# A change to a kernel

A Trainium2 kernel in Tile. Each change is traced through the code before it is run; then its result is given, and at the end why.

## The inputs

From the reference program:

~~~python
kernel_name = 'mk_cond_resid_d1_seqx_r4_586c96'
~~~

The reference program's inputs, by name, type and shape:

~~~text
x: float32 [128, 64, 1024]
cond_512: float32 [128, 128]
L0_cond_weights: float32 [4, 64, 64, 3]
L0_cond_biases: float32 [4, 64]
L0_cond_mod_w: float32 [4, 64, 128]
L0_cond_mod_b: float32 [4, 64]
~~~

## The kernel

This version passes the check below. Parts that the changes do not touch are left out, as marked.

~~~python
from contextlib import ExitStack
import concourse.bass as bass
import concourse.tile as tile
from concourse import mybir
from concourse._compat import with_exitstack
F32 = mybir.dt.float32
AF = mybir.ActivationFunctionType
ALU = mybir.AluOpType
PSUM = bass.MemoryType.PSUM
NL = 4
C = 64
K = 3
EPS = 1e-8
SCALE = 1.0 / float((C * K**2) ** 0.5)
BLUR2 = [x / 32.0 for x in (1.0, 6.0, 15.0, 20.0, 15.0, 6.0, 1.0)]
@with_exitstack
def kernel_body(
    ctx: ExitStack,
    tc: tile.TileContext,
    x: bass.AP,
    x_ends: bass.AP,
    params_s: bass.AP,
# ... lines 23 to 25 left out
):
    nc = tc.nc
    NP, P, NXC = x.shape
    B = 2 * NP
    NQ = B // 4
    HB = B // 2
    NT = 9
    T, Bo = slice(0, C), slice(C, P)
    HALF = (T, Bo)
    nc_v, nc_a, nc_g = nc.vector, nc.scalar, nc.gpsimd
    ctx.enter_context(tc.manual_schedule())
    const = ctx.enter_context(tc.tile_pool(name="const", bufs=1))
    setup = ctx.enter_context(tc.tile_pool(name="setup", bufs=2))
    wd_pool = ctx.enter_context(tc.tile_pool(name="wd_pool", bufs=4))
    s_pool = ctx.enter_context(tc.tile_pool(name="s_pool", bufs=4))
    r_pool = ctx.enter_context(tc.tile_pool(name="r_pool", bufs=2))
    wf_pool = ctx.enter_context(tc.tile_pool(name="wf_pool", bufs=3))
    tpool = ctx.enter_context(tc.tile_pool(name="tpool", bufs=2))
    mpool = ctx.enter_context(tc.tile_pool(name="mpool", bufs=1))
    gpool = ctx.enter_context(tc.tile_pool(name="gpool", bufs=1))
    opool = ctx.enter_context(tc.tile_pool(name="opool", bufs=2))
    ps_conv = ctx.enter_context(tc.tile_pool(name="ps_conv", bufs=2, space=PSUM))
    ps_w = ctx.enter_context(tc.tile_pool(name="ps_w", bufs=1, space=PSUM))
    ps_y = ctx.enter_context(tc.tile_pool(name="ps_y", bufs=1, space=PSUM))
    NM = 2 * C
    N1 = 16
    PS = NM + N1 + 2 * NL
    par_s = const.tile([P, PS + NM + B - N1], F32, name="par_s")
    KC = K * C
    par = const.tile([P, 8 * KC + C], F32, name="par")
# ... lines 56 to 66 left out
    def mwT(l):
        at = C * (l - 2) if l >= 2 else PS + C * l
        return par_s[:, at : at + C]
    def styT(bs):
        at = NM if bs.stop <= N1 else PS + NM - N1
        return par_s[:, at + bs.start : at + bs.stop]
    def weights(at):
        return par[:, at : at + KC].rearrange("i (k o) -> i k o", k=K)
    w1r, idn = weights(KC), par[:, 2 * KC : 2 * KC + C]
    wio = {2: weights(0), 3: weights(cuts[1]), 0: weights(cuts[2]), 1: weights(cuts[2] + KC)}
    woi = {2: weights(cuts[1] + KC), 0: weights(cuts[2] + 2 * KC), 1: weights(cuts[2] + 3 * KC)}
    NX = 2
    PL = NXC // 3
    Xs = [const.tile([P, 2, NXC], F32, name=f"X{i}") for i in range(NX)]
    def load(q, planes=slice(0, 3)):
        if q < NQ:
            at = slice(planes.start * PL, planes.stop * PL)
            for c in range(2):
                nc.sync.dma_start(Xs[q % NX][:, c, at], x[2 * q + c, :, at])
    one = const.tile([P, 1], F32, name="one")
    eps = const.tile([P, 1], F32, name="eps")
    Z = const.tile([P, 384], F32, name="Z")
    E = const.tile([P, NT, C], F32, name="E")
    w1s = const.tile([P, K + 1, K, C], F32, name="w1s")
# ... lines 91 to 96 left out
    Xe = const.tile([P, B, 8], F32, name="Xe")
    def unit(pool, name):
        if pool is ps_w:
            return [pool.tile([P, 512], F32, tag=f"u{r}", name=f"{name}_{r}") for r in range(2)]
        t = pool.tile([P, 2, 512], F32, tag="u", name=name)
        return [t[:, r, :] for r in range(2)]
    NB = 340
    Y = ps_y.tile([P, 2, 512], F32, name="Y")
    def zeros_to_y(sets, n, start=True):
        for i in range(sets):
            rows = HALF[i % 2]
            for cols in HALF:
                nc.tensor.matmul(
                    Y[cols, i % 2, :n],
                    Z[rows, :C],
                    Z[rows, :n],
                    start=start,
                    stop=True,
                    skip_group_check=not start,
                )
    sc, ssq, var, dm, nw = (
        const.tile([P, NL, B], F32, name=n) for n in ("sc", "ssq", "var", "dm", "nw")
    )
    wsq = const.tile([P, NL, K, C], F32, name="wsq")
    q2 = const.tile([P, NL, C], F32, name="q2")
    mbs = const.tile([P, NL], F32, name="mbs")
    def by_layer(ps, bs):
        n = bs.stop - bs.start
        return ps[:, : NL * n].rearrange("c (l b) -> c l b", l=NL)
    def mod_matmul(bs, ps, ls=range(NL)):
        for l in ls:
            for cols in HALF:
                nc.tensor.matmul(
                    by_layer(ps, bs)[cols, l], mwT(l), styT(bs), start=True, stop=True
                )
    def mod_scale(bs, src, ls):
        m = mbs[:, ls, None].to_broadcast([P, ls.stop - ls.start, bs.stop - bs.start])
        nc_v.scalar_tensor_tensor(
            sc[:, ls, bs], by_layer(src, bs)[:, ls], SCALE, m, op0=ALU.mult, op1=ALU.add
        )
    def mod_by_layer(bs, src, dst, f):
        for l in range(NL):
            nc_a.activation(
                dst[:, l, bs], by_layer(src, bs)[:, l], f, bias=mbs[:, l : l + 1], scale=SCALE
            )
    def mod_square(bs, ls=slice(0, NL)):
        nc_v.tensor_mul(ssq[:, ls, bs], sc[:, ls, bs], sc[:, ls, bs])
    def q2_sum(ls):
        nc_v.tensor_add(q2[T, ls], wsq[T, ls, 0, :], wsq[T, ls, 1, :])
        nc_v.tensor_add(q2[T, ls], q2[T, ls], wsq[T, ls, 2, :])
    def var_matmul(bs, ps, ls=range(NL), start=True):
        for l in ls:
            first = start if isinstance(start, bool) else l == start[0]
            for cols in HALF:
                nc.tensor.matmul(
                    by_layer(ps, bs)[cols, l],
                    q2[T, l, :],
                    ssq[T, l, bs],
                    start=first,
                    stop=True,
                    skip_group_check=not first,
                )
    def var_root(bs, src, ls=slice(0, NL), dst=None, eng=nc_a):
        src = by_layer(src, bs)[:, ls]
        dst = dm[:, ls, bs] if dst is None else dst
        nc_a.activation(dst, src, AF.Abs_reciprocal_sqrt, bias=eps)
        if eng is nc_a:
            nc_a.activation(var[:, ls, bs], src, AF.Identity, bias=eps)
        else:
            eng.tensor_scalar(var[:, ls, bs], src, EPS, None, op0=ALU.add)
    d2 = const.tile([P, 16], F32, name="d2")
    n2 = const.tile([P, 16], F32, name="n2")
    def newton(v, y, n):
        nc_v.tensor_mul(n, y, v)
        nc_v.scalar_tensor_tensor(n, n, -0.5, y, op0=ALU.mult, op1=ALU.mult)
        nc_v.scalar_tensor_tensor(y, n, 1.5, y, op0=ALU.add, op1=ALU.mult)
    def first_inverse(bs, src):
        var_root(bs, src, slice(2, 3), d2[:, None], nc_v)
        newton(var[:, 2, bs], d2, n2)
    def var_newton(bs, ls=slice(0, NL)):
        newton(var[:, ls, bs], dm[:, ls, bs], nw[:, ls, bs])
    ALT, ODD, DOWN = slice(0, 4, 2), slice(1, 4, 2), (slice(3, 4), slice(1, 2))
    tA, tB, tC, t0, t0b, t0c, t3, td, tb = (
        const.tile([P, NQ, 2], F32, name=n) for n in ("tA", "tB", "tC", "t0", "t0b", "t0c", "t3", "td", "tb")
    )
    def table(eng, t, bs, upper, lower, src, mul):
        qs = slice(bs.start // 4, bs.stop // 4)
        for rows, sel in ((T, upper), (Bo, lower)):
            sel = sel if isinstance(sel, tuple) else (sel,)
            n = 2 // len(sel)
            for i, s in enumerate(sel):
                v = src.rearrange("c (q s) -> c q s", s=4)[rows, :, s]
                dst = t[rows, qs, n * i : n * (i + 1)]
                if isinstance(mul, float):
                    eng.tensor_scalar_mul(dst, v, mul)
                else:
                    m = mul.rearrange("c (q s) -> c q s", s=4)[rows, :, s]
                    eng.tensor_mul(dst, v, m)
    def table_A(bs, d):
        table(nc_v, tA, bs, slice(0, 4, 3), slice(1, 3), sc[:, 3, bs], d)
    def table_B(bs):
        table(nc_g, tB, bs, ALT, DOWN, sc[:, 2, bs], sc[:, 1, bs])
    def table_0(bs):
        table(nc_g, t0, bs, ALT, ODD, sc[:, 0, bs], 1.0)
    def table_0_kinds():
        for t, f in ((t0b, 1.0 / 3.0), (t0c, -2.0)):
            nc_g.tensor_scalar_mul(t, t0, f)
    def table_C(bs, eng=nc_g):
        table(eng, tC, bs, slice(0, 2), slice(2, 4), dm[:, 1, bs], dm[:, 0, bs])
    def table_3(bs):
        table(nc_g, t3, bs, ALT, ODD, dm[:, 3, bs], var[:, 3, bs])
        table(nc_g, td, bs, slice(0, 2), slice(2, 4), dm[:, 3, bs], 1.0)
    def table_b(bs):
        table(nc_g, tb, bs, slice(0, 2), slice(2, 4), oc[:, bs], 1.0)
    def blur_scale(ks):
        for i in ks:
            nc_a.activation(w1s[:, i], w1r, AF.Copy, scale=BLUR2[i])
    def blur_matmul(ps, ks):
        n = len(BLUR2)
        plan = [[], []]
        for b in range(n):
            for r, (lo, hi) in enumerate(((0, 5), (5, NT))):
                i, j = max(lo, b), min(hi, b + K)
                if i < j:
                    plan[r].append((b, i, j, lo))
        plan[1].reverse()
        for k in ks:
            for r, rows in enumerate(HALF):
                if k >= len(plan[r]):
                    continue
                b, i, j, lo = plan[r][k]
                for cols in HALF:
                    nc.tensor.matmul(
                        ps[r][cols, C * (i - lo) : C * (j - lo)],
                        idn[rows],
                        w1s[rows, min(b, n - 1 - b), i - b : j - b],
                        start=False,
                        stop=(k == len(plan[r]) - 1),
                        skip_group_check=True,
                    )
    def blur_copy(ps, engs):
        for r, (i, j) in enumerate(((0, 5), (5, NT))):
            dst, src = E[:, i:j].rearrange("c e i -> c (e i)"), ps[r][:, : (j - i) * C]
            if engs[r] is nc_a:
                nc_a.copy(dst, src)
            else:
                engs[r].tensor_copy(dst, src)
    w3 = wio[3]
    Wq = {}
    chain = {}
    def scaled_copy(eng, dst, src, f):
        if eng is nc_a:
            nc_a.activation(dst, src, AF.Copy, scale=f)
        else:
            eng.tensor_scalar(dst, src, f, None, op0=ALU.mult)
    w3x = const.tile([P, 5, C], F32, name="w3x")
    w2n = const.tile([P, 2, C], F32, name="w2n")
    En = const.tile([P, 4, C], F32, name="En")
    def split_weights():
        nc_g.tensor_copy(w3x[:, :K], w3)
        nc_g.tensor_add(w3x[:, K:], w3[:, : K - 1], w3[:, 1:])
        nc_g.tensor_add(w2n, woi[2][:, : K - 1], woi[2][:, 1:])
        nc_g.tensor_scalar_mul(w2n, w2n, -1.0)
    def negated_taps():
        nc_g.tensor_scalar_mul(En, E[:, 1:8:2], -1.0)
    DIRECT = 3
    def scale3(q, engs=(nc_a, nc_a)):
        wd = []
        src = w3 if q < DIRECT else w3x
        n = src.shape[1]
        for j in range(2):
            t = wd_pool.tile([P, 5, C], F32, tag="wd", name=f"wd{q}_{j}")
            scaled_copy(engs[j], t[:, :n], src, tA[:, q, j : j + 1])
            wd.append(t)
        chain[q] = wd
    def tap_matmul(ps, wd, at, n, weight, taps, first=False, last=False):
        for r, rows in enumerate(HALF):
            for c, cols in enumerate(HALF):
                nc.tensor.matmul(
                    ps[r][cols, at * C : (at + n) * C],
                    weight[rows],
                    wd[c if r == 0 else 1 - c][rows, taps],
                    start=first,
                    stop=last,
                    skip_group_check=True,
                )
    def s_tiles(q):
        t = s_pool.tile([P, 2, 8, C], F32, tag="S", name=f"S{q}")
        return [t[:, r] for r in range(2)], t
    def flat(t):
        return t.rearrange("c a o -> c (a o)")
    EVEN = slice(0, K, 2)
    plain = set()
    def stage1(q, pool=None, engs=(nc_a, nc_a), between=None):
        wd = chain[q]
        ps = unit(pool or ps_w, f"psS{q}")
        plain.add(q)
        for k in range(K):
            tap_matmul(ps, wd, k, K, woi[2][:, k, :], slice(0, K), first=k == 0, last=k == K - 1)
        if between:
            between()
        st, _ = s_tiles(q)
        for r in range(2):
            scaled_copy(engs[r], flat(st[r][:, 2:7]), ps[r][:, : 5 * C], tB[:, q, r : r + 1])
        chain[q] = st
        return ps
    def stage1_a(q, ps=None):
        ps = ps or unit(ps_w, f"psS{q}")
        wd = chain[q]
        tap_matmul(ps, wd, 3, 2, woi[2][:, 0, :], EVEN, first=True)
        tap_matmul(ps, wd, 4, 2, woi[2][:, 2, :], EVEN)
        tap_matmul(ps, wd, 2, 1, woi[2][:, 1, :], slice(1, 2))
        st, t = s_tiles(q)
        for r in range(2):
            src = ps[r][:, 2 * C : 6 * C].rearrange("c (a o) -> c a o", o=C)
            scaled_copy(nc_a, st[r][:, 0:7:2], src, tB[:, q, r : r + 1])
        chain[q] = wd, ps, st, t
    def stage1_b(q, eng=nc_v):
        wd, ps, st, t = chain[q]
        tap_matmul(ps, wd, 3, 1, w2n[:, 0, :], slice(3, 4))
        tap_matmul(ps, wd, 5, 1, w2n[:, 1, :], slice(4, 5), last=True)
        for r in range(2):
            at = slice(3, 6, 1 if eng is nc_v else 2)
            sums = blocks(ps, at)[r]
            n = sums.shape[1]
            p1 = st[r][:, 0:1, :].to_broadcast([P, n, C])
            nc_v.scalar_tensor_tensor(
                st[r][:, at, :], sums, tB[:, q, r : r + 1], p1, op0=ALU.mult, op1=ALU.add
            )
        if eng is not nc_v:
            eng.tensor_add(t[:, :, 4], t[:, :, 4], t[:, :, 0])
        chain[q] = st
        whole[q] = t
    SHARED = 5, 6
    pshare = const.tile([P, 2, 2, C], F32, name="pshare")
    whole, shared_ps = {}, {}
    later = wsq.rearrange("c l k o -> c (l k) o")
    Ed, Wd = later[:, :6], later[:, 6:8]
    def tap_differences():
        d = Ed[:, :4].rearrange("c (a b) o -> c a b o", a=2)
        for b in range(2):
            nc_g.tensor_sub(d[:, :, b], E[:, 4 * b : 4 * b + 5 : 4], E[:, 2:7:4])
        nc_g.tensor_sub(Ed[:, 4:], En[:, 1:4:2], En[:, 2:3].to_broadcast([P, 2, C]))
    def share_sums(q):
        t = whole[q]
        nc_v.tensor_add(t[:, :, 1:8:6], t[:, :, 2:4], t[:, :, 4:6])
    def chain_matmul(dst, weight, st, slots, last=False):
        for r, rows in enumerate(HALF):
            for c, cols in enumerate(HALF):
                nc.tensor.matmul(
                    dst[r][cols],
                    weight[rows],
                    st[c if r == 0 else 1 - c][rows, slots, :],
                    start=False,
                    stop=last,
                    skip_group_check=True,
                )
    def share(q, ps):
        p12, p34 = (blocks(ps, slice(i, i + 1)) for i in SHARED)
        chain_matmul(p12, E[:, 2], chain[q], slice(1, 2))
        chain_matmul(p34, E[:, 6], chain[q], slice(1, 2))
        chain_matmul(p34, En[:, 2], chain[q], slice(7, 8))
    def share_out(q, ps):
        for r, src in enumerate(blocks(ps, slice(SHARED[0], SHARED[1] + 1))):
            nc_a.copy(pshare[:, r], src)
    def share_copy(q):
        ps = unit(ps_w, f"psR{q}")
        for r in range(2):
            nc_a.copy(
                ps[r][:, 2 * C : 6 * C].rearrange("c (a b o) -> c a b o", a=2, b=2),
                pshare[:, r, :, None, :].to_broadcast([P, 2, 2, C]),
            )
        shared_ps[q] = ps
    def stage2_rest(q):
        ps = shared_ps.pop(q)
        block = lambda i, n=1: [b[:, (i + 1) * C : (i + 1 + n) * C] for b in ps]
        apart = [b[:, C : 5 * C].rearrange("c (a b o) -> c a b o", a=2, b=2)[:, :, 0] for b in ps]
        plan = (
            (block(5, 2), E[:, 8], slice(4, 7, 2)),
            (block(5), E[:, 6], slice(6, 7)),
            (block(5), En[:, 3], slice(5, 6)),
            (apart, E[:, 0], slice(2, 7, 4)),
            (block(1), Ed[:, 0], slice(4, 5)),
            (block(2), Ed[:, 1], slice(2, 3)),
            (block(3), E[:, 2], slice(6, 7)),
            (block(3), Ed[:, 2], slice(4, 5)),
            (block(4), Ed[:, 3], slice(2, 3)),
            (block(4), E[:, 4], slice(6, 7)),
            (block(1, 2), En[:, 0], slice(3, 6, 2)),
            (block(2), En[:, 1], slice(3, 4)),
            (block(3), Ed[:, 4], slice(5, 6)),
            (block(4), Ed[:, 5], slice(3, 4)),
        )
        for n, (dst, weight, slots) in enumerate(plan):
            chain_matmul(dst, weight, chain[q], slots, n == len(plan) - 1)
        return ps
    def stage2(q, pool=None, engs=(nc_a, nc_a), between=None):
        st = chain[q]
        shared = q in shared_ps
        ps = stage2_rest(q) if shared else unit(pool or ps_w, f"psR{q}")
        for n, e in enumerate(() if shared else (-2, -1, 0, 1, 2, 3, 4, 5, 6)):
            if e % 2 == 0:
                a, lo, m, w = slice(2, 7, 2), e // 2 + 1, 3, E[:, e + 2]
            else:
                a, lo, m = slice(3, 6, 2), (e + 3) // 2, 2
                w = E[:, e + 2] if q in plain else En[:, (e + 1) // 2]
            for r, rows in enumerate(HALF):
                for c, cols in enumerate(HALF):
                    src = st[c if r == 0 else 1 - c]
                    nc.tensor.matmul(
                        ps[r][cols, (lo + 1) * C : (lo + 1 + m) * C],
                        w[rows],
                        src[rows, a, :],
                        start=(n == 0),
                        stop=(n == 8),
                        skip_group_check=True,
                    )
        if between:
            between()
        t = r_pool.tile([P, 2, 10, C], F32, tag="R", name=f"R{q}")
# ... lines 417 to 420 left out
    TAPS = slice(0, 9, 3), slice(1, 9, 3), slice(2, 9, 3)
    def tap(kind, g):
        return K * g + kind
    def new_w(q):
        Wq[q] = (
            wf_pool.tile([P, 9, 2, C], F32, tag="Wf", name=f"Wf{q}"),
            wf_pool.tile([P, 3, K, 2, C], F32, tag="H", name=f"H{q}"),
        )
    def tap_shares():
        nc_g.tensor_sub(Wd[:, 0], woi[0][:, 0, :], woi[0][:, 1, :])
        nc_g.tensor_sub(Wd[:, 1], woi[0][:, 2, :], woi[0][:, 1, :])
    def blocks(ps, at):
        return [b.rearrange("c (a o) -> c a o", o=C)[:, at, :] for b in ps]
    def same_row(dst, weight, t, slots, first=False, last=False):
        for r, rows in enumerate(HALF):
            for c, cols in enumerate(HALF):
                nc.tensor.matmul(
                    dst[r][cols],
                    weight[rows],
                    t[rows, c, slots, :],
                    start=first,
                    stop=last,
                    skip_group_check=True,
                )
    def w_by_group(q, r):
        return Wq[q][0][:, :, r].rearrange("c (g k) o -> c g k o", k=K)
    def stage3_out(q, ps, kinds, engs=(nc_a, nc_a)):
        for r in range(2):
            n = len(kinds)
            src = ps[r][:, : n * K * C].rearrange("c (g k o) -> c g k o", k=n, o=C)
            dst = w_by_group(q, r)[:, :, kinds[0] : kinds[0] + n]
            scaled_copy(engs[r], dst, src, t0[:, q, r : r + 1])
    def r_sums(q, eng):
        t = chain[q]
        for r in (slice(0, 2),) if eng is nc_v else PAIR:
            eng.tensor_add(t[:, r, 7:10], t[:, r, 0:6:2], t[:, r, 1:7:2])
    shared_w = {}
    def stage3_b(q, ps, ahead):
        new_w(q)
        t = chain[q]
        plan = (
            (slice(3, 4), w0s[1][:, 2, :], slice(5, 6)),
            (slice(3, 4), w0s[1][:, 1, :], slice(6, 7)),
            (slice(4, 5), w0s[2][:, 2, :], slice(6, 7)),
            (slice(0, 3), woi[0][:, 1, :], slice(7, 10)),
        )
        for i, (at, weight, slots) in enumerate(plan):
            if ahead and i == len(plan) - 1:
                share(ahead, ps)
            same_row(blocks(ps, at), weight, t, slots, i == 0, i == len(plan) - 1)
        pw = shared_w[q] = unit(ps_w, f"psW{q}")
        same_row(blocks(pw, slice(0, 1)), woi[0][:, 0, :], t, slice(0, 1))
        for r in range(2):
            src = ps[r][:, : K * C].rearrange("c (a o) -> c a o", o=C)
# ... lines 475 to 480 left out
    def stage3_a(q):
        t, pw = chain[q], shared_w.pop(q)
        plan = (
            (slice(1, 6, 2), Wd[:, 0], slice(1, 6, 2)),
            (slice(2, 7, 2), Wd[:, 1], slice(0, 5, 2)),
            (slice(2, 7, 2), woi[0][:, 0, :], slice(2, 7, 2)),
            (slice(3, 6, 2), woi[0][:, 2, :], slice(1, 4, 2)),
        )
        for i, (at, weight, slots) in enumerate(plan):
# ... lines 490 to 494 left out
    def stage3(q, part, pool=None, engs=(nc_a, nc_a)):
        t = chain[q]
        ps = unit(pool or ps_w, f"psW{q}_{part}")
        if part == 0:
            new_w(q)
        kinds = ((0, 1), (2,))[part]
        n = 0
        for i, kind in enumerate(kinds):
            for k in range(K):
                gs = [g for g in range(K) if 0 <= K * g + kind - k < 7]
                lo, m = gs[0], len(gs)
                first = K * lo + kind - k
                n += 1
                step = len(kinds)
                at = slice(i + step * lo, i + step * (lo + m - 1) + 1, step)
                same_row(
                    blocks(ps, at),
                    w0s[kind][:, k, :],
                    t,
                    slice(first, first + K * (m - 1) + 1, K),
                    n == 1,
                    n == K * len(kinds),
                )
        stage3_out(q, ps, kinds, engs)
        return ps
    def identity(q):
        for r in range(2):
            nc_a.activation(x3[:, r], idn3, AF.Copy, scale=t3[:, q, r : r + 1])
    def residual(q, made):
        W = Wq[q][0]
        if made:
            v = W[:, tap(1, 1)]
            nc_v.tensor_add(v, v, x3)
            return
        for r in range(2):
            v = W[:, tap(1, 1), r, :]
            nc_v.scalar_tensor_tensor(v, idn3, t3[:, q, r : r + 1], v, op0=ALU.mult, op1=ALU.add)
    def sum_of(out, x, f, y, op=ALU.add):
        nc_v.scalar_tensor_tensor(out, x, f, y, op0=ALU.mult, op1=op)
    def taps(q):
        W, H_ = Wq[q]
        merged = (*(W[:, i] for i in TAPS), *(H_[:, i] for i in range(3)))
        return [t.rearrange("c g r o -> c g (r o)") for t in merged]
    def combine_a(q, made=False):
        chain.pop(q)
        a, b, c, h1, h2, h3 = taps(q)
        sum_of(h1, c, -2.0, a)
        residual(q, made)
        sum_of(h3, h1, 1.0 / 6.0, b)
    def combine_b(q, steps=range(3)):
        a, b, c, h1, h2, h3 = taps(q)
        plan = (h2, c, -0.5, a), (h1, b, -3.0, h2, ALU.subtract), (h2, h2, -1.0 / 3.0, b)
        for i in steps:
            sum_of(*plan[i])
    NJ = NB + 2
    Ts = {}
    Gs = {}
    A = {}
    SLOT = {0: ("T04", 0), 4: ("T04", 1), 1: ("T12", 0), 2: ("T12", 1), 3: ("T3", 0)}
    BOTH_PAIRS = slice(0, 2)
    PAIR = slice(0, 1), slice(1, 2)
    def plane(buf, i, pairs=BOTH_PAIRS):
        at = PL * (2 - i) if i < 3 else PL * 2 + 1
        return buf[:, pairs, at : at + NJ]
    def t_tile(q, tag):
        if (q, tag) not in Ts:
            Ts[q, tag] = tpool.tile([P, 2, 1 + (tag != "T3"), PL], F32, tag=tag, name=f"{tag}_{q}")
        return Ts[q, tag]
    def g_tile(q):
        if q not in Gs:
            Gs[q] = gpool.tile([P, 2, 3 * PL], F32, tag="G", name=f"G{q}")
        return Xs[q % NX], Gs[q]
    def in3(q, pairs=BOTH_PAIRS):
        if q < NQ:
            X, t = Xs[q % NX], t_tile(q, "T3")
            nc_v.tensor_sub(t[:, pairs, 0, :NJ], plane(X, 3, pairs), plane(X, 1, pairs))
    def in_g01(q, pairs=BOTH_PAIRS):
        if q < NQ:
            X, g = g_tile(q)
            sum_of(g[:, pairs, PL:], X[:, pairs, : 2 * PL], 0.5, X[:, pairs, PL:], ALU.subtract)
    def in_g2(q, pairs=BOTH_PAIRS):
        if q < NQ:
            X, g = g_tile(q)
            sum_of(plane(g, 2, pairs), plane(X, 3, pairs), 0.5, plane(X, 2, pairs), ALU.subtract)
    def in1(q, eng):
        if q < NQ:
            t, g = t_tile(q, "T12"), Gs[q]
            eng.tensor_add(t[:, :, 0, :NJ], plane(g, 2), plane(g, 1))
    def in2(q, eng):
        if q < NQ:
            t, g = t_tile(q, "T12"), Gs[q]
            eng.tensor_sub(t[:, :, 1, :NJ], plane(g, 2), plane(g, 1))
    def in04(q, pairs=BOTH_PAIRS):
        if q < NQ:
            t, g = t_tile(q, "T04"), Gs[q]
            a, b = g[:, pairs, :NJ], g[:, pairs, 2 * PL : 2 * PL + NJ]
            both = lambda v, step: bass.AP(
                v.tensor, v.offset, [*(list(d) for d in v.ap[:-1]), [step, 2], [1, NJ]]
            )
            nc_v.tensor_sub(t[:, pairs, :, :NJ], both(a, PL), both(b, 1))
    def product(q, m, ps, groups=range(K)):
        W, H_ = Wq[q]
        tag, i = SLOT[m]
        for g in groups:
            for s, rows in enumerate(HALF):
                for c, cols in enumerate(HALF):
# ... lines 601 to 604 left out
                    nc.tensor.matmul(
                        ps[s][cols, :NB],
                        w,
                        Ts[q, tag][rows, c, i, g : g + NB],
                        start=(g == 0 and m == 3),
                        stop=(g == K - 1),
                        skip_group_check=True,
                    )
    def m_tile(tag, q, bufs=1):
        return mpool.tile([P, 2, NB], F32, tag=tag, name=f"{tag}_{q}", bufs=bufs)
    m3c, y1w = {}, {}
    def parts(q):
        if isinstance(A[q], list):
            return [(slice(s, s + 1), A[q][s][:, None, :NB]) for s in range(2)]
        return [(slice(0, 2), A[q][:, :, :NB])]
    def banks(q):
        return A[q] if isinstance(A[q], list) else [A[q][:, s] for s in range(2)]
    Y_banks = [Y[:, s] for s in range(2)]
    def open_a(q):
        A[q] = ps_conv.tile([P, 2, 512], F32, tag="u", name=f"psA{q}")
        return banks(q)
    def conv3(q, pool=None):
        if pool:
            A[q] = unit(pool, f"psA{q}")
        elif q not in A:
            open_a(q)
        product(q, 3, banks(q))
    def copy_m3(q):
        m3c[q] = m_tile("m3", q)
        for s, a in parts(q):
            nc_a.copy(m3c[q][:, s], a)
    def conv1(q, *groups):
        product(q, 1, banks(q), groups or range(K))
    def sum1(q):
        y1w[q] = m_tile("y1", q, 2)
        for s, a in parts(q):
            sum_of(y1w[q][:, s], a, 2.0, m3c[q][:, s])
    def conv2(q, *groups):
        product(q, 2, banks(q), groups or range(K))
    def sum2(q, steps=(0, 1), wide=True):
        if 0 in steps:
            m3 = m3c.pop(q)
            whole = parts(q) if wide else [(s, a[:, :NB]) for s, a in enumerate(banks(q))]
            for s, a in whole:
                sum_of(Y[:, s, :NB], m3[:, s], 3.0, a)
        for s, a in parts(q) if 1 in steps else ():
            nc_v.tensor_sub(y1w[q][:, s], y1w[q][:, s], a)
    def conv4(q, *groups):
        product(q, 4, Y_banks, groups or range(K))
    def conv0(q, *groups):
        product(q, 0, banks(q), groups)
    os = {}
    def output(q, i, s, eng=nc_a):
        if q not in os:
            os[q] = opool.tile([P, 2, K, NB], F32, tag="o", name=f"o{q}")
        d3, add = td[:, q, s : s + 1], tb[:, q, s : s + 1]
        src = (banks(q)[s][:, :NB], y1w[q][:, s], Y[:, s, :NB])[i]
        dst = os[q][:, s, i]
        if eng is nc_a:
            nc_a.activation(dst, src, AF.Identity, bias=add, scale=d3)
        else:
            eng.tensor_scalar(dst, src, d3, add, op0=ALU.mult, op1=ALU.add)
    def store(q, s, planes=slice(0, K), queue=nc.sync):
        queue.dma_start(
            out[q, :, s, planes.start * NB : planes.stop * NB],
            os[q][:, s, planes].rearrange("c i j -> c (i j)"),
        )
    raw = const.tile([P, 512], F32, name="raw")
    WIDE = 6
    ends_ps = {}
    def slot(matmuls, n, ps, wide=WIDE):
        matmuls(ps)
        ends_ps[0] = ps, max(n, wide)
    def last(i, n, j):
        ps, w = ends_ps[0]
        return ps[i][:, : n * w].rearrange("c (b j) -> c b j", b=n)[:, :, :j]
    a1, b1s, c0f, c2f, Da, oc = (
        const.tile([P, B], F32, name=n) for n in ("a1", "b1s", "c0f", "c2f", "Da", "oc")
    )
    wsum = const.tile([P, 3, C], F32, name="wsum")
    cc = [const.tile([P, B], F32, name=f"cc{l}") for l in range(2)]
    def weight_sums(*layers):
        for i in layers:
            w = (woi[1], wio[2], wio[3])[i]
            nc_g.tensor_add(wsum[:, i, :], w[:, 0, :], w[:, 1, :])
            nc_g.tensor_add(wsum[:, i, :], wsum[:, i, :], w[:, 2, :])
    w0s = [woi[0]] + [const.tile([P, K, C], F32, name=f"w0s{i}") for i in range(2)]
    idn3 = const.tile([P, C], F32, name="idn3")
    x3 = const.tile([P, 2, C], F32, name="x3")
    def scaled_weights():
        for t, f in zip(w0s[1:], (1.0 / 3.0, -2.0)):
            nc_g.tensor_scalar_mul(t, woi[0], f)
        nc_g.tensor_scalar_mul(idn3, idn, 1.0 / 3.0)
    def vector_a1(bs):
        nc_g.tensor_mul(a1[:, bs], sc[:, 2, bs], sc[:, 1, bs])
    def vector_Da(bs):
        nc_g.tensor_mul(Da[:, bs], sc[:, 3, bs], dm[:, 2, bs])
    def with_bias(dst, v, l, bs):
        n = bs.stop - bs.start
        nc_g.tensor_mul(dst[:, bs], v[:, bs], bb[:, l : l + 1].to_broadcast([P, n]))
    def vector_c0(bs):
        with_bias(c0f, dm[:, 1], 0, bs)
    def vector_b1(bs):
        with_bias(b1s, sc[:, 2], 1, bs)
    def vector_c2(bs):
        with_bias(c2f, sc[:, 3], 2, bs)
    def const_matmul(l, bs, ps):
        src = c0f if l == 0 else cc[l - 1]
        for cols in HALF:
            nc.tensor.matmul(
                ps[cols, : bs.stop - bs.start], wsum[T, l, :], src[T, bs], start=True, stop=True
            )
    def const_of(l, bs):
        n = bs.stop - bs.start
        at = NB + 4 + l * n
        return Y[:, 0, at : at + n]
    def var_of(bs):
        return Y[:, 0, NB + 4 + 3 * (bs.stop - bs.start) :]
    def const_first(l, bs):
        src = c0f if l == 0 else cc[l - 1]
        for cols in HALF:
            nc.tensor.matmul(
                const_of(l, bs)[cols],
                wsum[T, l, :],
                src[T, bs],
                start=False,
                stop=True,
                skip_group_check=True,
            )
    def const_rest(l, bs, src):
        src = src[:, : bs.stop - bs.start]
        if l == 2:
            nc_v.tensor_mul(oc[:, bs], src, dm[:, 3, bs])
            nc_v.tensor_scalar(oc[:, bs], oc[:, bs], bb[:, 3:4], None, op0=ALU.add)
        else:
            add, f = ((b1s, 2.0), (c2f, 1.0))[l]
            nc_v.tensor_mul(cc[l][:, bs], src, (a1, Da)[l][:, bs])
            nc_v.scalar_tensor_tensor(
                cc[l][:, bs], add[:, bs], f, cc[l][:, bs], op0=ALU.mult, op1=ALU.add
            )
    Xm = const.tile([P, B, 8], F32, name="Xm")
    Xs0 = [Xm[:, :HB], Xm[:, HB:]]
    a0, c0, a2, c2 = (const.tile([P, HB], F32, name=n) for n in ("a0", "c0", "a2", "c2"))
    g1 = const.tile([P, 6, C], F32, name="g1")
    Ye = [const.tile([P, HB, 8], F32, name=f"Ye{s}") for s in range(2)]
    Ue = [const.tile([P, HB, 11], F32, name=f"Ue{s}") for s in range(2)]
    Ve = [const.tile([P, HB, 12], F32, name=f"Ve{s}") for s in range(2)]
    Oe = const.tile([P, B, 3], F32, name="Oe")
    def zeros():
        for t in Ye:
            nc_g.memset(t[:, :, 0:1], 0.0)
            nc_g.memset(t[:, :, 7:8], 0.0)
        for t in Ue:
            nc_g.memset(t[:, :, 0:1], 0.0)
            nc_g.memset(t[:, :, 10:11], 0.0)
        for t in Ve:
            nc_g.memset(t[:, :, 0:2], 0.0)
            nc_g.memset(t[:, :, 10:12], 0.0)
        nc_g.memset(g1, 0.0)
    def spread(t, n):
        return t[:, :, None].to_broadcast([P, t.shape[1], n])
    def blurred(g, src, k1, k3, part):
        for b, f in list(enumerate((k1, k3, k3, k1)))[2 * part : 2 * part + 2]:
            dst = g[:, b : b + K, :]
            nc_v.scalar_tensor_tensor(dst, src, f, dst, op0=ALU.mult, op1=ALU.add)
    def setup_x(h):
        bs = slice(h * HB, (h + 1) * HB)
        nc_v.tensor_tensor(Xm[:, bs], Xe[:, bs], spread(sc[:, 0, bs], 8), op=ALU.mult)
    def setup0():
        for rows, bs in ((T, slice(0, HB)), (Bo, slice(HB, B))):
            nc_v.tensor_mul(a0[rows], dm[rows, 1, bs], dm[rows, 0, bs])
            nc_v.tensor_copy(c0[rows], c0f[rows, bs])
    def setup1(part):
        blurred(g1, woi[1], 0.25, 0.75, part)
    def setup3():
        for rows, bs in ((T, slice(0, HB)), (Bo, slice(HB, B))):
            nc_v.tensor_copy(a2[rows], Da[rows, bs])
            nc_v.tensor_copy(c2[rows], c2f[rows, bs])
    def ends_matmul(ps, n, taps, weight, moving, wide=WIDE):
        for i in reversed(range(taps)):
# ... lines 785 to 787 left out
            for r, rows in enumerate(HALF):
                for c, cols in enumerate(HALF):
                    dst = ps[r][cols, : HB * w].rearrange("c (b j) -> c b j", j=w)
                    nc.tensor.matmul(
# ... lines 792 to 795 left out
                        stop=(i == 0),
                        skip_group_check=True,
                    )
    def ends0(ps):
        ends_matmul(
            ps, 6, K, lambda i, r, c: wio[0][:, i, :], lambda i, r, c, m: Xs0[c][:, :, i : i + m]
        )
    def rest0():
        for s in range(2):
            dst = Ye[s][:, :, 1:7]
            nc_v.tensor_tensor(dst, last(s, HB, 6), spread(a0, 6), op=ALU.mult)
    def add0(s):
        dst = Ye[s][:, :, 1:7]
        nc_v.tensor_tensor(dst, dst, spread(c0, 6), op=ALU.add)
    def ends1(part):
        n = 5 - part
        def weight(i, r, c):
            return g1[:, 2 * i + (part if c == 0 else 1 - part), :]
        def moving(i, r, c, m):
            col = 2 - i + (c + part if c else 0)
            return Ye[c][:, :, col : col + m]
        return lambda ps: ends_matmul(ps, n, K, weight, moving)
    def rest1(part):
        n = 5 - part
        for h in range(2):
            bs = slice(h * HB, (h + 1) * HB)
            dst = Ue[h][:, :, 1 + part : 10 : 2]
            nc_v.tensor_tensor(dst, last(h, HB, n), spread(a1[:, bs], n), op=ALU.mult)
    def rest1_bias(h):
        bs = slice(h * HB, (h + 1) * HB)
        dst = Ue[h][:, :, 1:10]
        nc_v.scalar_tensor_tensor(
            dst, spread(b1s[:, bs], 9), 2.0, dst, op0=ALU.mult, op1=ALU.add
        )
    def rest1_edges(h):
        bs = slice(h * HB, (h + 1) * HB)
        for rows, col in ((T, 1), (Bo, 9)):
            dst = Ue[h][rows, :, col]
            nc_v.scalar_tensor_tensor(
                dst, b1s[rows, bs], -0.25, dst, op0=ALU.mult, op1=ALU.add
            )
    def ends2(ps):
        ends_matmul(
            ps,
            8,
            K,
            lambda i, r, c: wio[2][:, i, :],
            lambda i, r, c, m: Ue[c][:, :, i + r : i + r + m],
        )
    def rest2():
        for s in range(2):
            dst = Ve[s][:, :, 2:10]
            nc_v.tensor_tensor(dst, last(s, HB, 8), spread(a2, 8), op=ALU.mult)
    def add2(s):
        dst = Ve[s][:, :, 2:10]
        nc_v.tensor_tensor(dst, dst, spread(c2, 8), op=ALU.add)
    def blur_side(s, part):
        at = (2 * s, 0, 0)[part]
        src = (Ve[s], Ue[s], Ve[s])[part][:, :, at : at + 10 - part]
        dst = (Ue[s], Ve[s], Ue[s])[part][:, :, : 9 - part]
        nc_v.tensor_tensor(dst, src[:, :, :-1], src[:, :, 1:], op=ALU.add)
    def ends3(ps):
        ends_matmul(
            ps,
            3,
            K,
            lambda i, r, c: wio[3][:, i, :],
            lambda i, r, c, m: Ue[c][:, :, i : i + 5 : 2],
            wide=3,
        )
    def rest3():
        for h in range(2):
            bs = slice(h * HB, (h + 1) * HB)
            nc_v.scalar_tensor_tensor(
                Oe[:, bs],
                last(h, HB, 3),
                0.125,
                spread(dm[:, 3, bs], 3),
                op0=ALU.mult,
                op1=ALU.mult,
            )
    def rest3_bias(half):
        rows, xs = ((T, slice(1, 4)), (Bo, slice(4, 7)))[half]
        nc_v.scalar_tensor_tensor(
            Oe[rows], Oe[rows], bb[rows, 3:4], Xe[rows, :, xs], op0=ALU.add, op1=ALU.add
        )
        nc.sync.dma_start(out_ends[rows], Oe[rows].rearrange("c b j -> c (b j)"))
    PART = slice(0, 16), slice(16, 32), slice(32, B)
    pm = [unit(ps_conv, f"psM{i}") for i in range(2)]
    BOTH = nc_a, nc_v
    LATER = slice(PART[0].stop, B)
    n_later = NL * (B - PART[0].stop)
    L2, L01, L3 = slice(2, 3), slice(0, 2), slice(3, 4)
    first = PART[0]
    psB = [Y[:, r] for r in range(2)]
    zeros_to_y(2, 384)
    zeros_to_y(2, 96, False)
    nc_v.tensor_scalar_mul(mbs, mb, SCALE)
    mod_matmul(first, pm[0][0], (2, 3))
    nc_a.activation(wsq[T, 2], wio[2][T], AF.Square)
    blur_scale(range(2))
    mod_matmul(first, pm[1][0], (0, 1))
    zeros_to_y(2, 128, False)
    mod_scale(first, pm[0][0], slice(2, 4))
    mod_square(first, L2)
    q2_sum(L2)
    var_matmul(first, pm[0][1], (2,))
    mod_scale(first, pm[1][0], L01)
    mod_square(first, L01)
    mod_square(first, L3)
    table_B(first)
    table_0(first)
    first_inverse(first, pm[0][1])
    blur_scale(range(2, 4))
    nc_a.activation(wsq[T, 3], wio[3][T], AF.Square)
    blur_matmul(psB, range(5))
    table_A(first, d2)
    scale3(0, BOTH)
    for l in range(2):
        nc_a.activation(wsq[T, l], wio[l][T], AF.Square)
    blur_copy(psB, (nc_a, nc_a))
    q2_sum(L3)
    q2_sum(L01)
    scaled_weights()
    weight_sums(0)
    def rest_of_var():
        var_matmul(first, pm[0][1], (0, 1, 3))
        mod_matmul(LATER, pm[1][1], (0, 1))
    stage1(0, None, BOTH, rest_of_var)
    in_g01(0, PAIR[0])
    scale3(1)
    scale3(2)
    def rest_of_scales():
        var_root(first, pm[0][1], eng=nc_v)
        var_newton(first)
        table_C(first, nc_v)
    stage2(0, None, BOTH, rest_of_scales)
    mod_matmul(LATER, pm[1][1], (2, 3))
    nc_a.copy(raw[:, :n_later], pm[1][1][:, :n_later])
    for of in (vector_c0, vector_a1, vector_b1, table_3, vector_Da, vector_c2):
        of(first)
    weight_sums(1, 2)
    stage1(1, ps_conv)
    in_g01(0, PAIR[1])
    in3(0)
    nc_v.memset(Xs[1][:, :, 0:1], 0.0)
    load(1)
    stage3(0, 0, None, BOTH)
    stage3(0, 1, ps_conv, BOTH)
    const_first(0, first)
    stage1(2)
    combine_a(0)
    const_rest(0, first, const_of(0, first))
    in_g2(0)
    load(NX)
    split_weights()
    in1(0, nc_v)
    combine_b(0)
    in2(0, nc_v)
    stage2(1, ps_conv)
    conv3(0)
    copy_m3(0)
    const_first(1, first)
    const_rest(1, first, const_of(1, first))
    in3(1)
    stage3(1, 0)
    mod_by_layer(LATER, raw, sc, AF.Identity)
    conv1(0)
    const_first(2, first)
    sum1(0)
    in04(0)
    const_rest(2, first, const_of(2, first))
    table_b(first)
    for of in (table_B, vector_a1, table_0, vector_b1, vector_c2):
        of(PART[1])
    negated_taps()
    stage3(1, 1)
    mod_by_layer(LATER, raw, ssq, AF.Square)
    scale3(3)
    conv2(0)
    REST = PART[2]
    SLOTS = {
        10: (ends0, 6, rest0),
        14: (ends1(0), 5, lambda: rest1(0)),
        15: (ends1(1), 4, lambda: rest1(1)),
        19: (ends2, 8, rest2),
    }
    def high(n):
        return Y[:, 1, NB + 4 : NB + 4 + n]
    SMALL = {
        1: (0, PART[1]),
        2: (1, PART[1]),
        3: (2, PART[1]),
        4: (0, REST),
        5: (1, REST),
        6: (2, REST),
    }
    def small(q):
        l, bs = SMALL[q]
        dst = high(bs.stop - bs.start)
        src = c0f if l == 0 else cc[l - 1]
        for cols in HALF:
            nc.tensor.matmul(
                dst[cols], wsum[T, l, :], src[T, bs], start=False, stop=True, skip_group_check=True
            )
    def small_rest(q):
        l, bs = SMALL[q]
        const_rest(l, bs, high(bs.stop - bs.start))
    def layers(i, j):
        return REST, slice(i, j)
    EXTRA = {
        (1, 1): lambda: (small_rest(1), tap_shares()),
        (2, 1): lambda: (small_rest(2), var_root(REST, Y[:, 0])),
        (2, 2): lambda: (table_B(REST), vector_a1(REST)),
        (3, 0): lambda: (var_newton(*layers(2, 3)), var_newton(*layers(0, 2))),
        (3, 1): lambda: (table_A(REST, dm[:, 2, REST]), small_rest(3)),
        (3, 2): lambda: (
            table_b(PART[1]),
            (table_0(REST), table_0_kinds()),
            vector_b1(REST),
            vector_c0(REST),
        ),
    }
    TABLES = {
        4: lambda: (table_C(REST), vector_c2(REST), vector_Da(REST), tap_differences()),
        5: lambda: table_3(REST),
        6: zeros,
    }
    SIDE = {
        4: lambda: var_newton(*layers(3, 4)),
        5: lambda: small_rest(4),
        6: lambda: small_rest(5),
        7: lambda: (small_rest(6), table_b(REST)),
        8: lambda: setup_x(0),
        9: lambda: setup_x(1),
        10: setup0,
        11: lambda: add0(0),
        12: lambda: add0(1),
        13: lambda: setup1(0),
        15: setup3,
        16: lambda: rest1_bias(0),
        17: lambda: rest1_bias(1),
        18: lambda: (rest1_edges(0), rest1_edges(1)),
        20: lambda: add2(0),
        21: lambda: add2(1),
        22: lambda: blur_side(0, 0),
        23: lambda: blur_side(1, 0),
        24: lambda: blur_side(0, 1),
        25: lambda: blur_side(1, 1),
        26: lambda: blur_side(0, 2),
        27: lambda: blur_side(1, 2),
    }
    LATE = {13: lambda: setup1(1)}
    def extra(*at):
        EXTRA.get(at, lambda: None)()
    def side(work, q):
        work.get(q, lambda: None)()
    AHEAD = 3
    FIRST = AHEAD + 1
    def sharing(q):
        return FIRST < q < NQ - 4
    def late(q):
        return AHEAD <= q < NQ - 2
    def outputs(q, i):
        for r in range(2):
            output(q, i, r)
            if late(q):
                store(q, r, slice(i, i + 1))
    def early_turn(q):
        n, c, s = q + 1, q + 2, q + 3 + (q >= AHEAD)
        twice = q == AHEAD
        if q == 1:
            nc.sync.dma_start(Xe, x_ends)
        stage2(c)
        sum2(q, wide=False)
        if q == 0:
            in_g01(n)
        if q == 1:
            in_g2(n)
            load(n + NX)
        combine_a(n)
        combine_b(n)
        if q == 0:
            in_g2(n)
            load(n + NX)
        conv4(q)
        if q == 0:
            var_matmul(PART[1], var_of(PART[1]), start=False)
            var_root(PART[1], var_of(PART[1]))
            var_newton(PART[1])
            table_A(PART[1], dm[:, 2, PART[1]])
            for of in (table_C, vector_c0, table_3, vector_Da):
                of(PART[1])
        if q < 2:
            in1(n, nc_v)
            in2(n, nc_v)
        for i in range(2):
            output(q, 2, i)
        if late(q):
            for i in range(2):
                store(q, i, slice(2, K))
        stage3(c, 0)
        conv3(n)
        copy_m3(n)
        extra(q, 0)
        if q in SMALL:
            l, bs = SMALL[q]
            nc_v.memset(high(bs.stop - bs.start), 0.0)
        in04(n)
        if q:
            in3(c)
        if q > 1:
            in_g01(c)
        stage3(c, 1)
        conv0(q, 0)
        if q in SMALL:
            small(q)
        if q == 2:
            var_matmul(REST, Y[:, 0], start=(0,))
        conv1(n, 0)
        if twice:
            stage1(s - 1)
        else:
            stage1_a(s)
        conv1(n, 1, 2)
        outputs(q, 1)
        if q > 1:
            in_g2(c)
            if not late(q):
                load(c + NX)
        extra(q, 1)
        sum1(n)
        if q == 0:
            in3(c)
        if q == 1:
            in_g01(c)
        conv0(q, 1)
        if twice:
            stage1_a(s)
        else:
            stage1_b(s, nc_g)
        conv0(q, 2)
        for i in range(2):
            output(q, 0, i)
        conv2(n, 0)
        if twice:
            stage1_b(s, nc_g)
        if q == 0:
            in_g01(c)
        if q == 1:
            in_g2(c)
            load(c + NX)
        if q:
            in1(c, nc_g)
            in2(c, nc_g)
        extra(q, 2)
        scale3(s + 1)
        if q == AHEAD - 1:
            scale3(s + 2)
        conv2(n, 1, 2)
        for i in range(2):
            store(q, i, slice(0, 1 if late(q) else K))
    def turn_of(q):
        n, c, s = q + 1, q + 2, q + 4
        entry = q == FIRST
        stage2(c)
        if not entry:
            identity(n)
            if s < NQ:
                scale3(s)
        if entry:
            sum2(q, wide=False)
            conv4(q)
            combine_a(n)
            r_sums(c, nc_v)
        else:
            conv2(q)
            r_sums(c, nc_g)
            sum2(q)
            in2(n, nc_g)
        side(TABLES, q)
        for i in range(3):
            load(c + 1, slice(i, i + 1))
        stage3_b(c, open_a(n), c + 1 if sharing(q) else 0)
        if entry:
            conv0(q, 0, 1)
        else:
            combine_a(n, True)
            conv4(q)
        stage3_a(c)
        combine_b(n)
        conv3(n)
        copy_m3(n)
        if entry:
            outputs(q, 2)
        else:
            conv0(q, 0)
        if s < NQ:
            stage1_a(s)
        if not entry:
            outputs(q, 2)
        in04(n)
        in_g2(c)
        if not entry:
            in_g01(c)
        side(SIDE, q)
        if q in SMALL:
            l, bs = SMALL[q]
            nc_v.memset(high(bs.stop - bs.start), 0.0)
        conv0(q, *((2,) if entry else (1, 2)))
        if entry:
            conv1(n, 0, 1)
            outputs(q, 1)
        if s < NQ:
            stage1_b(s)
        if sharing(q + 1):
            share_sums(s)
        if entry:
            in_g01(c)
        if sharing(q):
            share_copy(c + 1)
        if not entry:
            outputs(q, 1)
        outputs(q, 0)
        if q in SLOTS:
            matmuls, width, rest = SLOTS[q]
            conv1(n, 0, 1)
            slot(matmuls, width, Y_banks)
            rest()
        if s == NQ:
            slot(ends3, 3, unit(ps_w, "psE"), 3)
            rest3()
        if q in SMALL:
            small(q)
        conv1(n, *((2,) if entry or q in SLOTS else range(K)))
        sum1(n)
        in3(c)
        side(LATE, q)
        if s == NQ:
            in04(c)
        in1(c, nc_g)
    for q in range(FIRST):
        early_turn(q)
    for q in range(FIRST, NQ - 3):
        turn_of(q)
    q, n, c = NQ - 3, NQ - 2, NQ - 1
    stage2(c)
    conv2(q)
    in2(n, nc_g)
    stage3(c, 0)
    sum2(q, (0,), False)
    combine_a(n)
    sum2(q, (1,))
    conv4(q)
    combine_b(n)
    conv3(n)
    outputs(q, 2)
    copy_m3(n)
    in_g01(c)
    in_g2(c)
    in3(c)
    stage3(c, 1)
    conv0(q, 0)
    conv1(n)
    outputs(q, 1)
    sum1(n)
    combine_a(c)
    combine_b(c, (0,))
    conv0(q, 1, 2)
    outputs(q, 0)
    conv2(n)
    sum2(n, (0,), False)
    combine_b(c, (1,))
    in1(c, nc_v)
    sum2(n, (1,))
    combine_b(c, (2,))
    in2(c, nc_v)
    q, n = NQ - 2, NQ - 1
    conv3(n)
    copy_m3(n)
    conv4(q, 0, 1)
    for i in range(2):
        output(q, 1, i)
    conv1(n)
    sum1(n)
    conv4(q, 2)
    for i in range(2):
        output(q, 2, i)
        store(q, i, slice(1, K))
    in04(n, PAIR[0])
    in04(n, PAIR[1])
    rest3_bias(0)
    conv0(q, 0)
    conv2(n)
    conv0(q, 1, 2)
    sum2(n, wide=False)
    for i in range(2):
        output(q, 0, i)
        store(q, i, slice(0, 1))
    q = NQ - 1
    for i, queue in enumerate((nc.sync, nc_a)):
        output(q, 1, i, nc_v)
        store(q, i, slice(1, 2), queue)
    rest3_bias(1)
    conv4(q)
    for i, (eng, queue) in enumerate(zip(BOTH, (nc.sync, nc_a))):
        output(q, 2, i, eng)
        store(q, i, slice(2, K), queue)
    conv0(q, *range(K))
    for i, (eng, queue) in enumerate(zip(BOTH, (nc_a, nc.sync))):
        output(q, 0, i, eng)
        store(q, i, slice(0, 1), queue)
def kernel(x, cond_512, L0_cond_weights, L0_cond_biases, L0_cond_mod_w, L0_cond_mod_b):
    import numpy as np
    import concourse.bacc as bacc
    from concourse.bass_utils import run_bass_kernel_spmd
    x, cond, wts, bs, mw, mb = (
        np.asarray(a)
        for a in (x, cond_512, L0_cond_weights, L0_cond_biases, L0_cond_mod_w, L0_cond_mod_b)
    )
    B, _, L = x.shape
    zero = np.zeros_like(x[:, :, :1])
    ends = np.stack(
        [np.concatenate(e, 2) for e in ((zero, x[:, :, :7]), (x[:, :, L - 7 :], zero))]
    )
    NBL = 170
    PL = 2 * NBL + 4
# ... lines 1323 to 1364 left out
    for name, a in ins.items():
        a = np.ascontiguousarray(a)
        arrays[f"in_{name}"] = a
        args.append(
            nc.dram_tensor(f"in_{name}", a.shape, mybir.dt.from_np(a.dtype), kind="ExternalInput").ap()
        )
    for i, shape in enumerate(([B // 4, 2 * C, 2, 6 * NBL], [2 * C, B * 3])):
        args.append(nc.dram_tensor(f"out_{i}", shape, F32, kind="ExternalOutput").ap())
# ... lines 1373 to 1381 left out
~~~

## The check

Each version is built for the chip and then run in the instruction-level simulator with its race detector on. The run must end, and the outputs must be finite and agree with the reference within bounds. A version can fail by a data race, a semaphore race, a deadlock, NaN or inf, wrong values, a read of memory that it has not written, or a refusal by the build. The simulator fills memory that was never written with NaN and refuses most reads of bytes that still belong to an earlier tile. Tile gives a tile its slot at its first write; tiles of one tag take their slots in the order in which the code first writes them, while other ready work may be reordered; a deadlock over slots is found when the kernel is built.

## Change 1, to the kernel above

~~~diff
--- before.py
+++ after.py
@@ -249,14 +249,18 @@
             nc_a.activation(dst, src, AF.Copy, scale=f)
         else:
             eng.tensor_scalar(dst, src, f, None, op0=ALU.mult)
-    w3x = const.tile([P, 5, C], F32, name="w3x")
+    w3x = const.tile([P, 6, C], F32, name="w3x")
     w2n = const.tile([P, 2, C], F32, name="w2n")
     En = const.tile([P, 4, C], F32, name="En")
     def split_weights():
         nc_g.tensor_copy(w3x[:, :K], w3)
-        nc_g.tensor_add(w3x[:, K:], w3[:, : K - 1], w3[:, 1:])
+        nc_g.tensor_add(w3x[:, K : K + 2], w3[:, : K - 1], w3[:, 1:])
         nc_g.tensor_add(w2n, woi[2][:, : K - 1], woi[2][:, 1:])
         nc_g.tensor_scalar_mul(w2n, w2n, -1.0)
+    w2o = const.tile([P, C], F32, name="w2o")
+    def outer_taps():
+        nc_g.tensor_add(w3x[:, K + 2], w3[:, 0], w3[:, 2])
+        nc_g.tensor_add(w2o, woi[2][:, 0], woi[2][:, 2])
     def negated_taps():
         nc_g.tensor_scalar_mul(En, E[:, 1:8:2], -1.0)
     DIRECT = 3
@@ -265,7 +269,7 @@
         src = w3 if q < DIRECT else w3x
         n = src.shape[1]
         for j in range(2):
-            t = wd_pool.tile([P, 5, C], F32, tag="wd", name=f"wd{q}_{j}")
+            t = wd_pool.tile([P, 6, C], F32, tag="wd", name=f"wd{q}_{j}")
             scaled_copy(engs[j], t[:, :n], src, tA[:, q, j : j + 1])
             wd.append(t)
         chain[q] = wd
@@ -303,9 +307,10 @@
     def stage1_a(q, ps=None):
         ps = ps or unit(ps_w, f"psS{q}")
         wd = chain[q]
-        tap_matmul(ps, wd, 3, 2, woi[2][:, 0, :], EVEN, first=True)
-        tap_matmul(ps, wd, 4, 2, woi[2][:, 2, :], EVEN)
-        tap_matmul(ps, wd, 2, 1, woi[2][:, 1, :], slice(1, 2))
+        for n, k in enumerate((1, 0, 2)):
+            at = (3, 2, 5)[k]
+            tap_matmul(ps, wd, at, 1, woi[2][:, k, :], slice(k, k + 1), first=n == 0)
+        tap_matmul(ps, wd, 4, 1, w2o, slice(5, 6))
         st, t = s_tiles(q)
         for r in range(2):
             src = ps[r][:, 2 * C : 6 * C].rearrange("c (a o) -> c a o", o=C)
@@ -324,7 +329,11 @@
                 st[r][:, at, :], sums, tB[:, q, r : r + 1], p1, op0=ALU.mult, op1=ALU.add
             )
         if eng is not nc_v:
-            eng.tensor_add(t[:, :, 4], t[:, :, 4], t[:, :, 0])
+            eng.tensor_sub(t[:, :, 1:8:6], t[:, :, 0:5:4], t[:, :, 2:7:4])
+            eng.tensor_add(t[:, :, 4], t[:, :, 1], t[:, :, 7])
+        else:
+            nc_g.tensor_add(t[:, :, 1], t[:, :, 2], t[:, :, 6])
+            nc_g.tensor_sub(t[:, :, 4], t[:, :, 4], t[:, :, 1])
         chain[q] = st
         whole[q] = t
     SHARED = 5, 6
@@ -968,6 +977,7 @@
     table_b(first)
     for of in (table_B, vector_a1, table_0, vector_b1, vector_c2):
         of(PART[1])
+    outer_taps()
     negated_taps()
     stage3(1, 1)
     mod_by_layer(LATER, raw, ssq, AF.Square)
@@ -1052,6 +1062,7 @@
         work.get(q, lambda: None)()
     AHEAD = 3
     FIRST = AHEAD + 1
+    SPREAD = 8
     def sharing(q):
         return FIRST < q < NQ - 4
     def late(q):
@@ -1198,7 +1209,8 @@
         in_g2(c)
         if not entry:
             in_g01(c)
-        side(SIDE, q)
+        if q < SPREAD:
+            side(SIDE, q)
         if q in SMALL:
             l, bs = SMALL[q]
             nc_v.memset(high(bs.stop - bs.start), 0.0)
@@ -1230,6 +1242,8 @@
         conv1(n, *((2,) if entry or q in SLOTS else range(K)))
         sum1(n)
         in3(c)
+        if q >= SPREAD:
+            side(SIDE, q)
         side(LATE, q)
         if s == NQ:
             in04(c)
~~~

### Trace

**Step 1, the hunks in order.**
- `w3x` grows from 5 to 6 blocks. `split_weights` narrows its sum to `w3x[:, K : K + 2]`. A new tile `w2o` [P, C] appears, and `outer_taps` writes `w3x[:, 5]` and `w2o` on `nc_g`.
- `scale3`: tag `"wd"` (4 slots) goes from 5 to 6 blocks.
- `stage1_a`: four one-block matmul groups into blocks 2, 3, 5 and 4 of the two `ps_w` banks. The last uses `w2o` and wd block 5.
- `stage1_b`: slot 4 of the `S` tile is now formed through slots 1 and 7 (`nc_g` branch), or through slot 1 on `nc_g` (`nc_v` branch).
- The setup calls `outer_taps()` before `negated_taps()`.
- `SPREAD = 8` is added.
- `turn_of`: `side(SIDE, q)` stays in place for q < 8. For q ≥ 8 it moves after `in3(c)`, just before `side(LATE, q)`.

**Step 2, who writes the new weights before they are read?**
`scale3(q)` takes `w3x` for q ≥ 3, with n = 6. The first such call is `scale3(3)` in the setup. Above it stand `split_weights()` (blocks 0 to 4) and `outer_taps()` (block 5 and `w2o`). For q = 0, 1, 2 the source is `w3` with 3 blocks, and `stage1` reads only `slice(0, K)`. `w2o` is first read by `stage1_a(3)` in `early_turn(0)`, which is later. Every operand on `nc_g` is in SBUF. Closed by the order `outer_taps()` … `scale3(3)`.

**Step 3, does `stage1_a` still form the right blocks?**
Write w for `woi[2]` and d for the scaled `w3` taps. k = 1 gives block 2 = w1d1, k = 0 gives block 3 = w0d0, and k = 2 gives block 5 = w2d2. Block 4 = (w0+w2)(d0+d2) = w0d0 + w0d2 + w2d0 + w2d2.
Only n = 0 has `first=True`. Its four matmuls cover both banks and both column halves once each, before any other block is written. The Trainium skill's PSUM page says that `first_mm` clears the bits of the whole bank on the written quadrants, and that a later matmul overwrites where the bit is clear. Blocks 3, 5 and 4 are therefore overwritten once, and `stage1_b` then accumulates on 3 and 5. Shapes are [64, 64] weights with a [64, 1, 64] moving operand, as the existing one-block group with `slice(3, 4)` uses. The values are sound.

**Step 4, does slot 4 come out as w0d2 + w1d1 + w2d0?**
After the copies, slot 0 = P1 (w1d1), slot 2 = S0 (w0d0), slot 6 = S4 (w2d2) and slot 4 = block 4, all times tB.
- `nc_g` branch: `1:8:6` selects slots 1 and 7, `0:5:4` selects 0 and 4, and `2:7:4` selects 2 and 6. Slot 1 = P1 − S0 and slot 7 = block 4 − S4. Their sum is w0d2 + w2d0 + P1.
- `nc_v` branch: `at` covers slots 3, 4 and 5, so slot 4 = block 4 + P1. `nc_g` sets slot 1 = S0 + S4 and subtracts it, giving the same result.

Slots 3 and 5 keep their former formula: block 3 is still w0d0 minus (w0+w1)(d0+d1), and block 5 the mirror. Both branches agree with the target.

**Step 5, can the scratch slots 1 and 7 harm the sharing path?**
`share_sums(s)` writes slots 1 and 7 from slots 2:4 and 4:6, and in `turn_of` it is called after `stage1_b(s)`. The read of slot 1 by `tensor_sub` on `nc_g`, then its overwriting on `nc_v`, is a tracked write-after-read on one tile. Its read of slot 4 waits for that subtraction. `stage2` itself reads slots 2 to 6 only. Closed by `share_sums(s)` standing after `stage1_b(s)`.

**Step 6, space.**
Growth is 4 × 256 + 256 + 256 = 1,536 bytes per partition. The plane layout gives NXC = 3 × 344 = 1,032. SIDE ends at 27 and `ends3` fires at s == NQ, which suggests NQ = 32 and B = 128. On these figures the printed const tiles come to 89,984 bytes. The pools come to 6,144 (wd) + 16,384 (S) + 10,240 (R) + 27,648 (Wf, H) + 27,520 (T tags) + 8,160 (m3, y1) + 8,256 (G) + 16,320 (o) = 120,672. The total is 210,656 against about 212,992 (208 KiB on the skill's SBUF page). It fits by about 2.3 KB, if the left-out lines 91 to 96 allocate nothing. This is tight, and nothing printed exceeds the limit.

**Step 7, the moved `side(SIDE, q)`: which turns read in the same turn what it writes?**
The stretch it now follows includes `if q in SLOTS: … slot(matmuls, width, Y_banks); rest()`. SLOTS holds 10, 14, 15 and 19.
- q = 8 and 9: `setup_x(0)` and `setup_x(1)` write `Xm`. Its reader `ends0` runs at q = 10, which is later.
- q = 10: SIDE gives `setup0`; SLOTS gives `(ends0, 6, rest0)`. `rest0` multiplies by `spread(a0, 6)`. `a0` is written in `setup0` by `nc_v.tensor_mul(a0[rows], …)`.

In the old order `setup0` stood before the slot. Now 10 < 8 is false, so the early call is skipped. `slot(ends0, …)` and `rest0()` run first, and `setup0` follows after `sum1(n)` and `in3(c)`.

**Step 8, is `a0` written anywhere earlier under any name?**
`a0` is a `const` tile of its own. `zeros` memsets `Ye`, `Ue`, `Ve` and `g1`, not `a0`. `setup0` is called only as SIDE[10], and no EXTRA, TABLES or LATE entry names it. The partly left-out `ends_matmul` handles weights and moving operands, and its arguments do not include `a0`. Turn 10 is inside `range(FIRST, NQ - 3)`. So at `rest0` all 128 partitions of `a0` are unwritten. Tile orders accesses by the order in which the code issues them, so the later write becomes a write after the read, and no wait brings the value forward. This is a read of memory never written, on every schedule.

**Step 9, the remaining turns.**
- q = 13: `setup1(0)` precedes LATE's `setup1(1)`, and `g1` is read from turn 14.
- q = 15: `setup3` writes `a2` and `c2`, read at 19 and after.
- q = 11 and 12: `add0` completes `Ye` before `ends1(0)` at 14.
- q = 16 to 18: the `Ue` biases and edges are done before `ends2` at 19.
- q = 20 to 27: `add2` and `blur_side` precede `ends3` at s == NQ, turn 28 for NQ = 32.

Only turn 10 is broken.

**Step 10, weighing.**
The tap algebra, PSUM bits, scratch slots and space hold on the printed lines. The certain fault is `rest0` reading `a0` before `setup0` has run. Any NaN in `Ye`, and from there in `out_ends`, would be its consequence, met after the read itself. The forecast is a failure by a read of never-written memory at turn 10.

Verdict before the run: it reads memory that it has not written, or goes out of bounds (chance of passing: 3 in 100).

### Result

The version read memory that it had not written, or went out of bounds.

~~~text
RuntimeError: Attempt to read data for sbuf tensor a0_162 (id: 55) accessed memory that's uninitialized
~~~

## Trying a fix

Step 8 found this fault: the `a0` of `a0_162` is the tile that `rest0` reads in turn 10 before `setup0` writes it. The write must precede that turn's slot; turn 9 supplies it late, since its inputs `dm` and `c0f` are complete after turn 3.

~~~diff
--- before.py
+++ after.py
@@ -1038,6 +1038,5 @@
         7: lambda: (small_rest(6), table_b(REST)),
         8: lambda: setup_x(0),
-        9: lambda: setup_x(1),
-        10: setup0,
+        9: lambda: (setup_x(1), setup0()),
         11: lambda: add0(0),
         12: lambda: add0(1),
~~~

`setup0` now runs late in turn 9, so `a0` is written before `rest0` in turn 10 and `c0` before `add0` in turns 11 and 12. No tile is added, and the other SIDE entries precede their readers by a turn. A second fault could still hide behind the first: a wrong value from the new tap sums, or a race on slots 1 and 7. The printed order and algebra speak against both. Chance of passing: 90 in 100.

The patched version passed the check.

The pass confirms that writing `a0` a turn earlier cures the fault; it was not run on a chip. Only `setup0`'s place in turn 10 is given up; by the printed order, raising `SPREAD` to 11 would also serve, which was not run. "complete after turn 3" holds for layers 0 and 1 of `dm`; layer 3 is refined in turn 4. "precede their readers by a turn" is false for turns 5 and 6: `small` reads `cc` in the same turn, behind the early call. It is also false for turn 13, where `setup1(1)` from `LATE` reads the blocks of `g1` that `setup1(0)` has just written.

## Why change 1 failed

The deciding rule is that Tile follows the issued order of a write and a read and cannot bring a later write forward; the order of the two rests on the printed code, and the message confirms the read of an unwritten `a0`. Before the change, `side(SIDE, q)` stood above the slot block and protected the read. A chip would multiply by whatever the tile held in SBUF, so wrong values would flow through `Ye` to `out_ends`; not run.

The trace in hindsight. The first forecast was right: step 7 found the inverted order and step 8 decided it. The recount gives 89,984 bytes for the const tiles, with the three tiles below 32 bytes padded, 120,672 for the pools and about 2,200 bytes left. Step 6 rested on an inferred NQ = 32 and on left-out lines; the simulator's read error shows that the build went through, so space was not refused. Step 9's claim that only turn 10 is broken agrees with the patched version, which passes with `setup0` alone moved. Steps 3 to 5 on the tap algebra fit that pass as well, since it keeps those lines.

To carry over. When a call that runs per-turn setup from a table is moved past other work in the same turn, list the turns in which both run and check, for each, whether one of them writes a tile that the other reads or writes. Where one does, the issued order decides which value is read, also when the tile holds an older value.
